# A change to a kernel

A Trainium2 kernel in Tile for eight cores. Each change is traced through the code before it is run; then its result is given, and at the end why.

## The inputs

From the reference program:

~~~python
kernel_name = 'mk_vit_tower_d1_tok_img256_r4_7624f6'
~~~

The reference program's inputs, by name, type and shape, before any split over the cores:

~~~text
x: bfloat16 [4, 64, 64, 64]
L0_tok_conv1_w: bfloat16 [16, 64]
L0_tok_conv1_b: bfloat16 [16]
L0_tok_bn_gamma: bfloat16 [16]
L0_tok_bn_beta: bfloat16 [16]
L0_tok_bn_mean: bfloat16 [16]
L0_tok_bn_var: bfloat16 [16]
L0_tok_conv2_w: bfloat16 [9, 16]
L0_tok_conv2_b: bfloat16 [9]
L0_attn_Wq: bfloat16 [64, 64]
L0_attn_bq: bfloat16 [64]
L0_attn_Wk: bfloat16 [64, 64]
L0_attn_bk: bfloat16 [64]
L0_attn_Wv: bfloat16 [64, 64]
L0_attn_bv: bfloat16 [64]
L0_attn_Wo: bfloat16 [64, 64]
L0_attn_bo: bfloat16 [64]
L0_ffn_gate_w: bfloat16 [64, 8]
L0_ffn_gate_b: bfloat16 [8]
L0_ffn_w1: bfloat16 [8, 64, 256]
L0_ffn_b1: bfloat16 [8, 256]
L0_ffn_w2: bfloat16 [8, 256, 64]
L0_ffn_b2: bfloat16 [8, 64]
~~~

## The kernel

This version passes the check below.

~~~python
import numpy as np
import ml_dtypes
import concourse.bass as bass
import concourse.tile as tile
from concourse import mybir
from concourse.libnrt import PhysicalAddress, logical_to_physical_core_id
from concourse.replica_groups import get_dma_mask_from_physical
F32 = mybir.dt.float32
BF = mybir.dt.bfloat16
AF = mybir.ActivationFunctionType
OP = mybir.AluOpType
AX = mybir.AxisListType
ET = mybir.EngineType
G = [list(range(8))]
BIG = 1.0e20
CAP = 2560
def input_shard_spec():
    return {"x": (("core_a", "core_b"), None, None, None)}
def _route(arm, r):
    me = arm.logical
    p = logical_to_physical_core_id(me - me % 8 + r, arm.node_id_4)
    q = PhysicalAddress.from_phys(p)
    return q.pnc, q.rid, get_dma_mask_from_physical(int(arm) % 128, p)
def _mask_between(arm, src, dst):
    base = arm.logical - arm.logical % 8
    a = logical_to_physical_core_id(base + src, arm.node_id_4)
    b = logical_to_physical_core_id(base + dst, arm.node_id_4)
    return get_dma_mask_from_physical(a, b)
def _consts():
    p = np.arange(128)
    ident = np.eye(128, dtype=np.float32)
    key = (p % 32) * 4 + p // 32
    lt = (key[:, None] < key[None, :]).astype(np.float32)
    bdiag = (p[:, None] // 32 == p[None, :] // 32).astype(np.float32)
    tie = np.zeros((128, 128), np.float32)
    tie[:, 0:8] = 8 - np.arange(8)[None, :]
    tie[0:8, 8:16] = np.eye(8)
    tie[0:8, 16:24] = -BIG * (1 - np.eye(8))
    tie[0, 32] = 1.0
    cen = np.eye(128, dtype=np.float32)
    cen[63, 0:64] -= 1.0
    cen[127, 64:128] -= 1.0
    sel = np.zeros((2, 64, 4, 2, 64), np.float32)
    for e in range(8):
        sel[:, e, e // 2, e % 2, :] = 1.0
    spread = np.zeros((128, 128), np.float32)
    for o in range(17):
        spread[o, o::32] = 1.0
    return np.concatenate([ident, bdiag, spread, tie, lt, cen, sel.reshape(128, 512)], axis=1).astype(ml_dtypes.bfloat16)
def kernel(tc, ins, outs):
    nc = tc.nc
    V, S, T, P = nc.vector, nc.scalar, nc.tensor, nc.gpsimd
    mm = T.matmul
    out = outs[0]
    cst_d = nc.inline_tensor(_consts(), name="cst_d")
    before = (np.arange(8)[None, :] < np.arange(8)[:, None]).astype(np.float32)
    bef_d = nc.inline_tensor(before.astype(ml_dtypes.bfloat16), name="bef_d")
    with (
        tc.sbuf_pool(name="sb", bufs=1) as sb,
        tc.sbuf_pool(name="wk", bufs=2) as wk,
        tc.psum_pool(name="ps", bufs=1) as ps,
    ):
        def t(shape, dt, name):
            return sb.tile(shape, dt, name=name)
        def psS():
            return ps.tile([128, 1024], F32, name="Sx", tag="S", bufs=2)
        def psH(shape=(128, 512), dt=F32):
            return ps.tile(list(shape), dt, name="Hx", tag="H", bufs=2)
        UY = ps.tile([128, 1024], F32, name="UY")
        region = tc.manual_schedule(engines={ET.PE, ET.Activation, ET.DVE, ET.Pool, ET.SP})
        region.__enter__()
        S.preload_act_table_set("natural_log_exp_and_others")
        xin = ins["x"]
        xc = t([64, 4, 2, 512], BF, "xc")
        xcv = xin[0].rearrange("c (q g r) w -> c q g (r w)", q=4, g=2)
        xo = t([128, 18, 64], BF, "xo")
        par = t([32, 14], BF, "par")
        w1T = t([64, 32], BF, "w1T")
        cst = t([128, 1280], BF, "cst")
        V.memset(w1T[:], 0.0)
        V.memset(par[:], 0.0)
        V.memset(par[:, 0:1], 1.0)
        V.memset(par[:, 4:5], 1.0)
        warm = t([128, 512], BF, "warm")
        V.memset(warm[:], 0.0)
        V.memset(xo[0:32, 0:1, :], 0.0)
        V.memset(xo[96:128, 17:18, :], 0.0)
        def col(v):
            return v[:].unsqueeze(1)
        nc.sync.dma_start(out=xc[:, :, 0, :], in_=xcv[:, :, 0, :])
        S.dma_start(out=w1T[:, 0:16], in_=ins["L0_tok_conv1_w"].rearrange("o c -> c o"))
        nc.sync.dma_start(out=xc[:, :, 1, :], in_=xcv[:, :, 1, :])
        S.dma_start(out=cst[:, 0:512], in_=cst_d[:, 0:512])
        for k, nm in enumerate(("bn_var", "bn_gamma", "bn_mean", "conv1_b", "bn_beta")):
            (P if k % 2 else S).dma_start(out=par[0:16, k:k + 1], in_=col(ins["L0_tok_" + nm]))
        S.dma_start(out=par[0:16, 5:14], in_=ins["L0_tok_conv2_w"].rearrange("k o -> o k"))
        P.dma_start(out=par[16:17, 5:14], in_=ins["L0_tok_conv2_b"][:].unsqueeze(0))
        pid = nc.sync.partition_id()
        chan = bass.ds((pid % 2) * 32, 32)
        for q in range(4):
            lo, hi = q * 16 - 1, q * 16 + 17
            a, b = max(lo, 0), min(hi, 64)
            nc.sync.dma_start(
                out=xo[q * 32:q * 32 + 32, a - lo:a - lo + b - a, :],
                in_=xin[0, chan, a:b, :])
        wqkv = t([64, 3, 64], BF, "wqkv")
        bqkv = t([64, 3, 1], BF, "bqkv")
        for k, nm in enumerate("qkv"):
            nc.sync.dma_start(out=wqkv[:, k, :], in_=ins["L0_attn_W" + nm][:, :])
            P.dma_start(out=bqkv[:, k, :], in_=col(ins["L0_attn_b" + nm]))
        wo = t([64, 64], BF, "wo")
        nc.sync.dma_start(out=wo[:], in_=ins["L0_attn_Wo"][:, :])
        bo_bc = t([128, 64], BF, "bo_bc")
        nc.sync.dma_start(out=bo_bc[:], in_=ins["L0_attn_bo"][:].unsqueeze(0).to_broadcast([128, 64]))
        ident = cst[:, 0:128]
        bdiag = cst[:, 128:256]
        tie = cst[:, 384:392]
        nc.sync.dma_start(out=cst[:, 512:1280], in_=cst_d[:, 512:1280])
        lt = cst[:, 512:640]
        cen = cst[:, 640:768]
        sel = cst[:, 768:1280].rearrange("p (k m) -> p k m", k=4)
        gw = t([128, 8], BF, "gw")
        for h in range(2):
            nc.sync.dma_start(out=gw[64 * h:64 * h + 64], in_=ins["L0_ffn_gate_w"][:, :])
        w1 = t([128, 4, 256], BF, "w1")
        w1s = t([128, 4, 256], BF, "w1s")
        w1v = ins["L0_ffn_w1"].rearrange("(k e) d f -> e d k f", e=2)
        b1v = ins["L0_ffn_b1"].rearrange("(k e) f -> e k f", e=2)
        for h in range(2):
            nc.sync.dma_start(out=w1[64 * h:64 * h + 64], in_=w1v[h])
        w2 = t([128, 2, 8, 64], BF, "w2")
        for c in range(2):
            nc.sync.dma_start(out=w2[:, c], in_=ins["L0_ffn_w2"][:, c * 128:c * 128 + 128, :].rearrange("e f d -> f e d"))
        b2p = t([128, 64], BF, "b2p")
        P.memset(b2p[:], 0.0)
        nc.sync.dma_start(out=b2p[0:8, :], in_=ins["L0_ffn_b2"][:, :])
        bef = t([128, 8], BF, "bef")
        nc.sync.dma_start(out=bef[:], in_=bef_d[bass.ds(pid, 1), :].to_broadcast([128, 8]))
        eps = t([128, 1], F32, "eps")
        V.memset(eps[:], 1e-5)
        Yt = t([128, 16, 66], BF, "Yt")
        V.memset(Yt[:, :, 0:1], 0.0)
        V.memset(Yt[:, :, 65:66], 0.0)
        ones = t([128, 128], BF, "ones")
        P.memset(ones[:], 1.0)
        nhalf = t([128, 16], F32, "nhalf")
        V.memset(nhalf[:], -0.5)
        e0 = t([64, 1], F32, "e0")
        xx = t([128, 2, 2, 512], BF, "xx")
        xkv = [xx[:, g, 0, :].rearrange("p (t w) -> p t w", w=64) for g in range(2)]
        for g in range(2):
            V.memset(xkv[g][:, :, 63:64], 1.0)
        wrm = psS()
        for k in range(8):
            mm(wrm[:, (k % 2) * 512:(k % 2) * 512 + 512], warm[:, 0:128], warm[:], start=True, stop=True)
        spf = t([32, 128], F32, "spf")
        V.tensor_copy(spf[:], cst[0:32, 256:384])
        lnp = t([32, 4], F32, "lnp")
        S.activation(lnp[:, 2:3], par[:, 0:1], AF.Ln, bias=eps[0:32])
        S.activation(lnp[:, 3:4], lnp[:, 2:3], AF.Exp, scale=-0.5)
        tb = t([32, 1], F32, "tb")
        V.tensor_sub(tb[:], par[:, 3:4], par[:, 2:3])
        V.tensor_mul(lnp[:, 0:1], lnp[:, 3:4], par[:, 1:2])
        V.scalar_tensor_tensor(lnp[:, 1:2], tb[:], lnp[:, 0:1], par[:, 4:5], op0=OP.mult, op1=OP.add)
        psb = psH()
        mm(psb[:, 0:2], spf[:], lnp[:, 0:2], start=True, stop=True)
        pc2 = psH()
        mm(pc2[:, 0:9], cst[0:32, 256:384], par[:, 5:14], start=True, stop=True)
        sbias = t([128, 2], F32, "sbias")
        V.tensor_copy(sbias[:], psb[:, 0:2])
        c2s = t([128, 9], F32, "c2s")
        V.tensor_copy(c2s[:], pc2[:, 0:9])
        stat = t([128, 9, 128], BF, "stat")
        pconv = psS()
        for g in range(2):
            for q in range(4):
                mm(pconv[q * 32:q * 32 + 32, g * 512:g * 512 + 512], w1T[:], xc[:, q, g, :],
                   start=True, stop=True, tile_position=(0, q * 32))
        for g in range(2):
            S.activation(Yt[:, g * 8:g * 8 + 8, 1:65],
                         pconv[:, g * 512:g * 512 + 512].rearrange("p (r w) -> p r w", w=64),
                         AF.Relu, bias=sbias[:, 1:2], scale=sbias[:, 0:1])
        for i in range(3):
            V.tensor_tensor(stat[:, 3 * i:3 * i + 3, :], c2s[:, 3 * i:3 * i + 3].unsqueeze(2).to_broadcast([128, 3, 128]),
                            bdiag.unsqueeze(1).to_broadcast([128, 3, 128]), op=OP.mult)
        V.tensor_copy(e0[:], cst[0:64, 0:1])
        hps = [UY[:, 0:512], UY[:, 512:1024]]
        hv = [hps[k].rearrange("p (t w) -> p t w", w=64) for k in range(2)]
        TAPS = ((0, 1), (2, 5), (3, 4), (6, 7), (8,))
        wds, prs = {}, {}
        def wd_mm(n):
            g, taps = n // 5, TAPS[n % 5]
            wds[n] = psS()
            for z, k in enumerate(taps):
                j = k % 3
                mm(wds[n][:, z * 512:z * 512 + 512], stat[:, k, :],
                   Yt[:, 8 * g:8 * g + 8, 2 - j:66 - j], start=True, stop=True)
        def xrow(g, k):
            i = k // 3
            return xo[:, i + 8 * g:i + 8 * g + 8, :].rearrange("p r w -> p (r w)")
        def inv_mul(n):
            g, m = n // 5, n % 5
            taps = TAPS[m]
            wd = wds.pop(n)
            pr = wk.tile([128, 2, 8, 64], BF, name="pr", bufs=6)
            prs[n] = pr
            prf = pr[:].rearrange("p z r w -> p z (r w)")
            if m in (0, 2, 3):
                wb = wk.tile([128, 2, 512], BF, name="wb")
                S.activation(wb[:].rearrange("p z f -> p (z f)"), wd[:], AF.Copy)
                if m == 2:
                    P.tensor_tensor(prf[:, 0], xrow(g, taps[0]), wb[:, 0], op=OP.mult)
                    V.tensor_tensor(prf[:, 1], xrow(g, taps[1]), wb[:, 1], op=OP.mult)
                else:
                    V.tensor_tensor(prf, xrow(g, taps[0]).unsqueeze(1).to_broadcast([128, 2, 512]), wb[:], op=OP.mult)
            else:
                for z, k in enumerate(taps):
                    V.tensor_tensor(prf[:, z], xrow(g, k), wd[:, z * 512:z * 512 + 512], op=OP.mult)
        def inv_acc(g, k, pr, start=False, stop=False):
            j = k % 3
            ho = hv[g]
            if j == 1:
                mm(ho, ident, pr, start=start, stop=stop, skip_group_check=True)
            elif j == 0:
                mm(ho[:, :, 1:64], ident, pr[:, :, 0:63], start=start, stop=stop, skip_group_check=True)
            else:
                mm(ho[:, :, 0:63], ident, pr[:, :, 1:64], start=start, stop=stop, skip_group_check=True)
        def inv_step(n):
            g, m = n // 5, n % 5
            inv_mul(n)
            if m == 3:
                V.tensor_tensor(prs[n][:], prs[n][:], prs[n - 3][:], op=OP.add)
            if n + 2 < 10:
                wd_mm(n + 2)
            if m == 2:
                inv_acc(g, 4, prs[n][:, 1], start=True)
            if m == 3:
                inv_acc(g, 2, prs[n - 2][:, 0])
                inv_acc(g, 5, prs[n - 2][:, 1])
            if m == 4:
                inv_acc(g, 3, prs[n - 2][:, 0])
        def inv_end(g):
            inv_acc(g, 6, prs[5 * g + 3][:, 0])
            inv_acc(g, 7, prs[5 * g + 3][:, 1])
            inv_acc(g, 8, prs[5 * g + 4][:, 0], stop=True)
        h0b = t([128, 16, 64], F32, "h0b")
        hsb = t([128, 16, 64], F32, "hsb")
        xcq = t([128, 8, 64], F32, "xcq")
        lnt = {}
        def ln_stats(g):
            st = t([128, 8, 6], F32, f"st{g}")
            for k in range(8):
                V.bn_stats(st[:, k, :], hps[g][:, k * 64:k * 64 + 64])
            ms, d, va, rs, nm, lv = (t([128, 8], F32, f"{x}{g}") for x in ("ms", "dl", "va", "rs", "nm", "lv"))
            V.tensor_sub(d[:], st[:, :, 1], st[:, :, 4])
            V.tensor_add(va[:], st[:, :, 2], st[:, :, 5])
            V.scalar_tensor_tensor(d[:], d[:], 0.25, d[:], op0=OP.mult, op1=OP.mult)
            V.scalar_tensor_tensor(va[:], va[:], 1.0 / 64.0, d[:], op0=OP.mult, op1=OP.add)
            S.activation(lv[:], va[:], AF.Ln, bias=eps[:])
            S.activation(rs[:], lv[:], AF.Exp, scale=-0.5)
            V.tensor_add(ms[:], st[:, :, 1], st[:, :, 4])
            V.scalar_tensor_tensor(xcq[:, 4:8], ms[:, 4:8].unsqueeze(2).to_broadcast([128, 4, 64]), -0.5, hv[g][:, 4:8, :], op0=OP.mult, op1=OP.add)
            V.scalar_tensor_tensor(nm[:], ms[:], -0.5, rs[:], op0=OP.mult, op1=OP.mult)
            V.tensor_tensor(xkv[g][:, 4:8, 0:63], xcq[:, 4:8, 0:63], rs[:, 4:8].unsqueeze(2).to_broadcast([128, 4, 63]), op=OP.mult)
            for k in range(4):
                S.activation(xkv[g][:, k, 0:63], hv[g][:, k, 0:63], AF.Identity, bias=nm[:, k:k + 1], scale=rs[:, k:k + 1])
        def keep_h(g):
            S.activation(hsb[:, 8 * g:8 * g + 8, :], hv[g], AF.Copy)
            P.tensor_tensor(h0b[:, 8 * g:8 * g + 8, :], hsb[:, 8 * g:8 * g + 8, :], bo_bc[:].unsqueeze(1).to_broadcast([128, 8, 64]), op=OP.add)
        qT = t([128, 16, 128], BF, "qT")
        qTv = qT[:].rearrange("p (u h) k -> p h u k", h=2)
        xTv = [xx[:, g, 1, :].rearrange("p (u k) -> p u k", k=128) for g in range(2)]
        def turn(g):
            ptx = psH((128, 1024), BF)
            for u in range(4):
                T.transpose(ptx[:, u * 128:u * 128 + 128], xx[:, g, 0, u * 128:u * 128 + 128], ident)
            V.tensor_copy(xx[:, g, 1, :], ptx[:, 0:512])
        def query(g):
            for h in range(2):
                pq = psH()
                mm(pq[:], aT[64 * h:64 * h + 64, :], xTv[g][64 * h:64 * h + 64], start=True, stop=True)
                o, i = qTv[:, h, 4 * g:4 * g + 4, :], pq[:].rearrange("p (u k) -> p u k", k=128)
                if h:
                    S.activation(o, i, AF.Copy)
                else:
                    V.tensor_copy(o, i)
        xx2 = t([128, 2, 2, 512], BF, "xx2")
        def swap(g):
            with tc.collective(replica_groups=G, shared_outs=[xx2[:, g]], sems=1, stream=f"x{g}") as cc:
                for arm in tc.SwitchCoreId([ET.Pool]):
                    pnc, rid, msk = _route(arm, arm.logical % 8 ^ 1)
                    cc.remote_dma(xx2[:, g], xx[:, g], remote_sem=cc.sems[0], pid=pnc, routing_id=rid, dma_engine_mask=msk)
                cc.wait_inc(cc.sems[0], bin(msk).count("1"), acquire=[xx2[:, g]])
        def XK(s, q):
            return (xx, xx2)[s][:, q // 8, 0, (q % 8) * 64:(q % 8) * 64 + 64]
        def XT(s, u):
            return (xx, xx2)[s][:, u // 4, 1, (u % 4) * 128:(u % 4) * 128 + 128]
        wf = t([64, 3, 64], F32, "wf")
        wkm = t([64, 64], F32, "wkm")
        aT = t([128, 128], BF, "aT")
        wov = t([128, 65], BF, "wov")
        mq = t([128, 2], BF, "mq")
        def weights_qk():
            P.tensor_tensor(wf[:], wqkv[:], wqkv[:, :, 63:64].to_broadcast([64, 3, 64]), op=OP.subtract)
            P.tensor_copy(wkm[:], wf[:, 1, :])
            P.tensor_copy(wf[:, 0, 63:64], bqkv[:, 0, :])
            P.tensor_copy(wkm[:, 63:64], bqkv[:, 1, :])
            P.tensor_copy(wf[:, 2, 63:64], bqkv[:, 2, :])
            pw = psH()
            for h in range(2):
                for c in range(2):
                    mm(pw[64 * h:64 * h + 64, 64 * c:64 * c + 64], wf[:, 0, :], wf[:, 1, :], start=True, stop=True, tile_position=(0, 64 * h))
                mm(pw[64 * h:64 * h + 64, 192:193], wf[:, 0, :], e0[:], start=True, stop=True, tile_position=(0, 64 * h))
                mm(pw[64 * h:64 * h + 64, 193:194], wkm[:], e0[:], start=True, stop=True, tile_position=(0, 64 * h))
            V.tensor_scalar(aT[:], pw[:, 0:128], 0.125, None, op0=OP.mult)
            V.tensor_copy(mq[:], pw[:, 192:194])
        def weights_v():
            pwo = psH((128, 1024), BF)
            T.transpose(pwo[0:64, 0:64], wo[:], ident[0:64, 0:64])
            woT = t([64, 64], F32, "woT")
            V.tensor_copy(woT[:], pwo[0:64, 0:64])
            pv = psH()
            for h in range(2):
                mm(pv[64 * h:64 * h + 64, 0:64], wf[:, 2, :], woT[:], start=True, stop=True, tile_position=(0, 64 * h))
            V.tensor_copy(wov[:, 0:64], pv[:, 0:64])
            V.tensor_copy(wov[0:64, 64:65], cst[0:64, 63:64])
            V.tensor_copy(wov[64:128, 64:65], cst[64:128, 127:128])
        gws = t([128, 8], BF, "gws")
        def weights_ffn():
            for n in range(2):
                pf1 = psH()
                mm(pf1[:], cen, w1[:, 2 * n:2 * n + 2, :], start=True, stop=True)
                V.tensor_copy(w1s[:, 2 * n:2 * n + 2, :], pf1[:].rearrange("p (k f) -> p k f", k=2))
            for h in range(2):
                nc.sync.dma_start(out=w1s[64 * h + 63:64 * h + 64], in_=b1v[h:h + 1])
            pgw = psH()
            mm(pgw[:, 0:8], cen, gw[:], start=True, stop=True)
            V.tensor_copy(gws[0:64], pgw[0:64, 0:8])
            gwh = t([128, 8], BF, "gwh")
            V.tensor_copy(gwh[64:128], pgw[64:128, 0:8])
            V.tensor_tensor(gws[64:128], pgw[64:128, 0:8], gwh[64:128], op=OP.subtract)
            nc.sync.dma_start(out=gws[63:64], in_=ins["L0_ffn_gate_b"][:].unsqueeze(0))
        rmask = t([128, 16], F32, "rmask")
        def row_mask():
            pm = [psH(), psH()]
            for k in range(16):
                h = k % 2
                mm(pm[h][:, (k // 2) * 2:(k // 2) * 2 + 2], XT(0, k // 2)[64 * h:64 * h + 64], mq[64 * h:64 * h + 64, :], start=True, stop=True)
            msk2 = t([128, 16, 2], F32, "msk2")
            for h in range(2):
                V.tensor_scalar(msk2[:].rearrange("p (u h) c -> p h u c", h=2)[:, h],
                                pm[h][:, 0:16].rearrange("p (u c) -> p u c", c=2), 0.0, None, op0=OP.not_equal)
            V.tensor_mul(rmask[:], msk2[:, :, 0], msk2[:, :, 1])
        h1 = t([128, 16, 64], F32, "h1")
        ysc = t([128, 16, 64], F32, "ysc")
        oneh = t([128, 16, 2, 64], BF, "oneh")
        lm = t([128, 16, 8], F32, "lm")
        P.memset(oneh[:], 0.0)
        cum = t([128, 17, 8], F32, "cum")
        P.memset(cum[:, 0, :], 0.0)
        allc = t([128, 8, 8], BF, "allc")
        cnt = t([128, 8], BF, "cnt")
        gate = t([128, 16], F32, "gate")
        def send_counts():
            V.tensor_copy(cnt[:], cum[:, 16, :])
            with tc.collective(replica_groups=G, shared_outs=[allc[:]], sems=1, stream="y") as cc:
                inc = cc.remote_dma_broadcast_einops(allc[:], cnt[:], remote_sem=cc.sems[0], repeat="R p f -> S p R f")
                cc.wait_inc(cc.sems[0], inc, acquire=[allc[:]])
        def keep():
            ex = t([128, 16, 8], F32, "ex")
            S.activation(ex[:], lm[:], AF.Exp)
            sm = t([128, 16], F32, "sm")
            sc = t([128, 16], F32, "sc")
            V.tensor_reduce(sm[:], ex[:], axis=AX.X, op=OP.add)
            V.reciprocal(sc[:], sm[:])
            offs = t([128, 8, 8], BF, "offs")
            V.tensor_tensor(offs[:], allc[:], bef[:].unsqueeze(2).to_broadcast([128, 8, 8]), op=OP.mult)
            pp = psH()
            mm(pp[:, 0:8], lt, cnt[:], start=True, stop=False)
            for r in range(8):
                mm(pp[:, 0:8], ones[:], offs[:, r, :], start=False, stop=(r == 7))
            kp = t([128, 16, 8], F32, "kp")
            V.tensor_tensor(kp[:], cum[:, 1:17, :], pp[:, 0:8].unsqueeze(1).to_broadcast([128, 16, 8]), op=OP.add)
            V.scalar_tensor_tensor(kp[:], kp[:], float(CAP), oneh[:, :, 0, 0:8], op0=OP.is_le, op1=OP.mult)
            V.tensor_reduce(gate[:], kp[:], axis=AX.X, op=OP.add)
            V.tensor_mul(gate[:], gate[:], sc[:])
        blocks = [(0, 2), (2, 4), (6, 4), (10, 4), (14, 2)]
        steps = []
        for b, (t0, nt) in enumerate(blocks):
            kt = 8 // nt
            grp = []
            for s in range(2):
                for u in range(0, 8, kt // 2):
                    grp.append([(s, h, u + k) for k in range(kt // 2) for h in range(2)])
            for n, keys in enumerate(grp):
                steps.append((b, n, len(grp), keys))
        NS = len(steps)
        sts, pts = {}, {}
        UYv = UY[:].rearrange("p (r c) -> p r c", r=2)
        def qk_ops(g):
            b, n, N, keys = steps[g]
            t0, nt = blocks[b]
            w = nt * 128
            st = psS()
            sts[g] = st
            def pair(k2):
                for c in range(2):
                    for h in range(2):
                        s, hh, u = keys[2 * k2 + h]
                        kk = h * (len(keys) // 2) + k2
                        mm(st[64 * c:64 * c + 64, kk * w:kk * w + w], XT(s, u)[64 * h:64 * h + 64, 64 * c:64 * c + 64],
                           qT[64 * h:64 * h + 64, t0:t0 + nt, :], start=True, stop=True, tile_position=(64 * h, 64 * c))
            for k2 in range(len(keys) // 2):
                pair(k2)
        def emit_exp(g):
            pt = wk.tile([128, 1024], BF, name="pt", bufs=6)
            S.activation(pt[:], sts.pop(g)[:], AF.Exp)
            pts[g] = pt
        def emit_pv(g):
            b, n, N, keys = steps[g]
            t0, nt = blocks[b]
            w = nt * 128
            pt = pts.pop(g)
            nk = len(keys)
            for k2 in range(nk // 2):
                for c in range(2):
                    s, h, u = keys[2 * k2 + c]
                    kk = c * (nk // 2) + k2
                    for r in range(2):
                        mm(UYv[64 * c:64 * c + 64, r, 0:w], XK(s, 2 * u + h)[64 * r:64 * r + 64],
                           pt[64 * r:64 * r + 64, kk * w:kk * w + w],
                           start=(n == 0 and k2 == 0), stop=(n == N - 1 and k2 == nk // 2 - 1),
                           tile_position=(64 * r, 64 * c), skip_group_check=True)
        x2b = [t([128, 4, 2, 64], BF, f"x2b{k}") for k in range(2)]
        for o in x2b:
            P.memset(o[:, :, :, 63:64], 1.0)
        clk = {"now": 0.0, "dve": 0.0, "act": 0.0, "pe": 0.0}
        def dv(cost, after=0.0):
            clk["dve"] = max(clk["dve"], clk["now"], after) + cost
            return clk["dve"]
        def pe(cost):
            clk["pe"] = max(clk["pe"], clk["now"]) + cost
            return clk["pe"] + 0.1
        def evac(o, i, cols, fast):
            if fast:
                S.activation(o, i, AF.Copy)
                return clk["pe"] + 0.25 + cols / 1200
            V.tensor_copy(o, i)
            return dv(0.065 + cols / 960, clk["pe"] + 0.1)
        tail = []
        def EE():
            return V if tail else P
        def chain(b):
            t0, nt = blocks[b]
            tl = slice(t0, t0 + nt)
            nn = slice(0, nt)
            N = nt * 128
            uc = wk.tile([128, 2, N], BF, name="uc", tag="uc")
            if tail:
                S.activation(uc[:, 0], UYv[:, 0, 0:N], AF.Copy)
                V.tensor_copy(uc[:, 1], UYv[:, 1, 0:N])
                dv(0.07 + N / 960)
            else:
                V.tensor_copy(uc[:], UYv[:, :, 0:N])
                dv(0.07 + 2 * N / 960, clk["pe"] + 0.1)
            yield clk["dve"] + 0.1, 0.3
            pa = psH()
            pav = pa[:, 0:nt * 65].rearrange("p (t w) -> p t w", w=65)
            for k in range(nt):
                for r in range(2):
                    mm(pav[:, k, :], uc[:, r, k * 128:k * 128 + 128], wov[:], start=(r == 0), stop=(r == 1))
            pe(0.05 + nt * 0.07)
            rz = wk.tile([128, 4], F32, name="rz")
            V.reciprocal(rz[:, nn], pav[:, :, 64])
            V.tensor_mul(rz[:, nn], rz[:, nn], rmask[:, tl])
            V.tensor_tensor(h1[:, tl, :], pav[:, :, 0:64], rz[:, nn].unsqueeze(2).to_broadcast([128, nt, 64]), op=OP.mult)
            V.tensor_tensor(h1[:, tl, :], h1[:, tl, :], h0b[:, tl, :], op=OP.add)
            st = wk.tile([128, 4, 6], F32, name="stb")
            for k in range(nt):
                V.bn_stats(st[:, k, :], h1[:, t0 + k, :])
            mean = wk.tile([128, 4], F32, name="meanb")
            var = wk.tile([128, 4], F32, name="varb")
            d = wk.tile([128, 4], F32, name="db")
            rs = wk.tile([128, 4], F32, name="rsb")
            xc = wk.tile([128, 4, 64], F32, name="xcen")
            EE().tensor_tensor(d[:, nn], st[:, nn, 1], st[:, nn, 4], op=OP.subtract)
            EE().tensor_tensor(var[:, nn], st[:, nn, 2], st[:, nn, 5], op=OP.add)
            EE().tensor_tensor(d[:, nn], d[:, nn], d[:, nn], op=OP.mult)
            EE().tensor_scalar(d[:, nn], d[:, nn], 0.25, 1e-5, op0=OP.mult, op1=OP.add)
            EE().tensor_scalar(var[:, nn], var[:, nn], 1.0 / 64.0, None, op0=OP.mult)
            EE().tensor_tensor(var[:, nn], var[:, nn], d[:, nn], op=OP.add)
            if tail:
                lnv = wk.tile([128, 4], F32, name="lnv")
                S.activation(lnv[:, nn], var[:, nn], AF.Ln)
                S.activation(rs[:, nn], lnv[:, nn], AF.Exp, scale=-0.5)
            else:
                P.tensor_tensor(rs[:, nn], var[:, nn], nhalf[:, nn], op=OP.pow)
            V.tensor_tensor(mean[:, nn], st[:, nn, 1], st[:, nn, 4], op=OP.add)
            V.scalar_tensor_tensor(xc[:, nn], mean[:, nn].unsqueeze(2).to_broadcast([128, nt, 64]), -0.5, h1[:, tl, :], op0=OP.mult, op1=OP.add)
            x2 = x2b[b % 2]
            EE().tensor_tensor(x2[:, nn, 0, 0:63], xc[:, nn, 0:63], rs[:, nn].unsqueeze(2).to_broadcast([128, nt, 63]), op=OP.mult)
            EE().tensor_copy(x2[:, nn, 1, 0:63], x2[:, nn, 0, 0:63])
            dv(0.35 + nt * 0.33, clk["pe"] + 0.1)
            yield clk["dve"] + (0.5 if tail else 2.0 + nt * 0.2), 0.3
            pt = psH((128, 1024), BF)
            for k in range(nt):
                T.transpose(pt[:, k * 128:k * 128 + 128], x2[:, k].rearrange("p a w -> p (a w)"), ident)
            pe(0.05 + nt * 0.07)
            x2T = wk.tile([128, 512], BF, name="x2T", bufs=3)
            yield evac(x2T[:, 0:N], pt[:, 0:N], N, tail) + 0.1, 0.15
            while b > 0 and b - 1 not in gated:
                yield clk["now"] + 0.1, 0.2
            gated.add(b)
            pg = psH()
            pgv = pg[:, 0:nt * 8].rearrange("p (t e) -> p t e", e=8)
            for k in range(nt):
                mm(pgv[:, k, :], x2T[:, k * 128:k * 128 + 128], gws[:], start=True, stop=True)
            pe(nt * 0.04)
            mx = wk.tile([128, 4], F32, name="mx")
            V.tensor_reduce(mx[:, nn], pgv, axis=AX.X, op=OP.max)
            V.tensor_tensor(lm[:, tl], pgv, mx[:, nn].unsqueeze(2).to_broadcast([128, nt, 8]), op=OP.subtract)
            eq = wk.tile([128, 4, 8], F32, name="eq")
            V.scalar_tensor_tensor(eq[:, nn], lm[:, tl], 0.0, tie.unsqueeze(1).to_broadcast([128, nt, 8]), op0=OP.is_equal, op1=OP.mult)
            V.tensor_reduce(mx[:, nn], eq[:, nn], axis=AX.X, op=OP.max)
            V.tensor_tensor(oneh[:, tl, 0, 0:8], eq[:, nn], mx[:, nn].unsqueeze(2).to_broadcast([128, nt, 8]), op=OP.is_equal)
            EE().tensor_copy(oneh[:, tl, 1, 0:8], oneh[:, tl, 0, 0:8])
            dv(0.5 + nt * 0.02, clk["pe"] + 0.1)
            for k in range(t0, t0 + nt):
                EE().tensor_tensor(cum[:, k + 1, :], cum[:, k, :], oneh[:, k, 0, 0:8], op=OP.add)
            if b == len(blocks) - 1:
                send_counts()
            yield clk["dve"] + 0.1, 0.3
            pt = psH((128, 1024), BF)
            for k in range(nt):
                T.transpose(pt[:, k * 128:k * 128 + 128], oneh[:, t0 + k].rearrange("p a w -> p (a w)"), ident)
            pe(0.05 + nt * 0.07)
            ohT = wk.tile([128, 512], BF, name="ohT", bufs=3)
            yield evac(ohT[:, 0:N], pt[:, 0:N], N, tail) + 0.1, 0.25, 2
            xm = wk.tile([128, 4, 512], BF, name="xm", bufs=3)
            for k2 in range(2):
                oh = [psH(), psH()]
                for c in range(2):
                    for h in range(2):
                        mm(oh[h][64 * c:64 * c + 64, 0:N], sel[64 * h:64 * h + 64, 2 * k2 + h, 64 * c:64 * c + 64], ohT[64 * h:64 * h + 64, 0:N],
                           start=True, stop=True, tile_position=(64 * h, 64 * c))
                pe(N / 1950)
                for h in range(2):
                    V.tensor_tensor(xm[:, 2 * k2 + h, 0:N], x2T[:, 0:N], oh[h][:, 0:N], op=OP.mult)
                    dv(0.065 + N / 960, clk["pe"] + 0.1)
                yield clk["dve"] - (0.5 if k2 == 0 else 0.0), 0.27 if k2 == 0 else N / 975, 2 if k2 == 0 else 1
            hs = wk.tile([128, 2, 512], BF, name="hs", bufs=3)
            for f in range(2):
                ph = psH()
                for k in range(4):
                    mm(ph[:, 0:N], w1s[:, k, f * 128:f * 128 + 128], xm[:, k, 0:N], start=(k == 0), stop=(k == 3))
                    if k == 1:
                        pe(N / 975)
                        hold.add(b)
                        yield clk["now"], N / 975
                        hold.discard(b)
                pe(N / 975)
                if tail:
                    S.activation(hs[:, f, 0:N], ph[:, 0:N], AF.Relu)
                else:
                    V.tensor_scalar(hs[:, f, 0:N], ph[:, 0:N], 0.0, None, op0=OP.max)
                    dv(0.065 + N / 960, clk["pe"] + 0.1)
                yield clk["now"] if f == 0 else clk["dve"] + 0.1, N / 975 if f == 0 else 0.53
            ym = wk.tile([128, 4, 8, 64], BF, name="ym", bufs=3)
            for q in range(nt):
                py = psH()
                for f in range(2):
                    mm(py[:], hs[:, f, q * 128:q * 128 + 128], w2[:, f], start=(f == 0), stop=(f == 1))
                pe(0.53)
                V.tensor_tensor(ym[:, q], py[:].rearrange("p (e d) -> p e d", e=8), oneh[:, t0 + q, 0, 0:8].unsqueeze(2).to_broadcast([128, 8, 64]), op=OP.mult)
                dv(0.6, clk["pe"] + 0.1)
                EE().tensor_tensor(ym[:, q, 0:4], ym[:, q, 0:4], ym[:, q, 4:8], op=OP.add)
                EE().tensor_tensor(ym[:, q, 0:2], ym[:, q, 0:2], ym[:, q, 2:4], op=OP.add)
                EE().tensor_tensor(ym[:, q, 0], ym[:, q, 0], ym[:, q, 1], op=OP.add)
                if q < nt - 1:
                    yield clk["dve"] - 0.65, 0.53
            yield clk["dve"] + (0.2 if tail else 0.9), 0.15
            pb = psH()
            for q in range(nt):
                mm(pb[:, q * 64:q * 64 + 64], ohT[:, q * 128:q * 128 + 128], b2p[:], start=True, stop=True)
            pe(0.15)
            V.tensor_tensor(ysc[:, tl, :], ym[:, nn, 0, :], pb[:, 0:nt * 64].rearrange("p (t w) -> p t w", w=64), op=OP.add)
            dv(0.065 + nt * 0.067)
        chains = []
        gated = set()
        hold = set()
        def pump(lead, budget, switch):
            on = False
            for c in sorted(chains, key=lambda c: (c[0] in gated, c[0])):
                while True:
                    if hold - {c[0]} and c[4] > 1:
                        break
                    extra = 0.0 if on else switch
                    if c[2] > clk["now"] + lead or max(clk["pe"], clk["now"]) + c[3] + extra > clk["now"] + budget:
                        break
                    clk["pe"] = max(clk["pe"], clk["now"]) + extra
                    on = on or c[3] > 0
                    try:
                        r = next(c[1])
                        c[2], c[3], c[4] = r[0], r[1], r[2] if len(r) > 2 else 1
                    except StopIteration:
                        chains.remove(c)
                        break
        def start(b):
            gen = chain(b)
            r = next(gen)
            chains.append([b, gen, r[0], r[1], 1])
        STEP = 0.93
        first1 = min(g for g in range(NS) if steps[g][3][0][2] >= 4)
        wd_mm(0)
        wd_mm(1)
        for n in range(5):
            inv_step(n)
        inv_step(5)
        inv_end(0)
        weights_qk()
        ln_stats(0)
        inv_step(6)
        inv_step(7)
        turn(0)
        query(0)
        inv_step(8)
        qk_ops(0)
        emit_exp(0)
        inv_step(9)
        qk_ops(1)
        emit_exp(1)
        inv_end(1)
        ln_stats(1)
        for g in range(2, first1):
            qk_ops(g)
            emit_exp(g)
        turn(1)
        query(1)
        keep_h(0)
        keep_h(1)
        weights_v()
        row_mask()
        if True:
            held = []
            for g in range(NS):
                b, n, N, keys = steps[g]
                clk["now"] = g * STEP
                if g + 1 < NS:
                    if g + 1 >= first1:
                        qk_ops(g + 1)
                        emit_exp(g + 1)
                    pe(0.3)
                if g == first1 - 1:
                    swap(0)
                    swap(1)
                if g == first1 + 1:
                    weights_ffn()
                if g > 0:
                    held.append(g - 1)
                if not (b > 0 and 1 <= n <= 2) and g >= first1:
                    for p in held:
                        emit_pv(p)
                        pe(0.27)
                    held = []
                if n == 0 and b > 0:
                    start(b - 1)
                pump(0.6, 1.5, 0.22)
            emit_pv(NS - 1)
            clk["now"] = NS * STEP
            pe(0.2)
            tail.append(1)
            start(len(blocks) - 1)
            while chains:
                pump(0.0, 0.8, 0.1)
                clk["now"] += 0.1
        region.__exit__(None, None, None)
        ob = t([128, 16, 64], BF, "ob")
        keep()
        V.tensor_tensor(ysc[:], ysc[:], gate[:].unsqueeze(2).to_broadcast([128, 16, 64]), op=OP.mult)
        V.tensor_tensor(ob[:], ysc[:], h1[:], op=OP.add)
        every = t([128, 8, 1024], BF, "every")
        obf = ob[:].rearrange("p t w -> p (t w)")
        with tc.collective(replica_groups=G, shared_outs=[every[:]], sems=1, stream="z") as cc:
            for arm in tc.SwitchCoreId([ET.Pool]):
                r = arm.logical % 8
                if r:
                    pnc, rid, msk = _route(arm, 0)
                    cc.remote_dma(every[:, r, :], obf, remote_sem=cc.sems[0], pid=pnc, routing_id=rid, dma_engine_mask=msk)
                else:
                    cc.wait_entry_barrier(synchronizes=[every[:]])
                    cc.wait_inc(cc.sems[0], sum(bin(_mask_between(arm, k, 0)).count("1") for k in range(1, 8)), acquire=[every[:]])
        ov = out.rearrange("b (h c q r) w -> q c (b h) (r w)", h=2, c=32, q=4)
        with tc.If(nc.partition_id() == 0):
            for r in range(8):
                eng = nc.sync if r % 2 else nc.scalar
                eng.dma_start(out=ov[:, :, r], in_=every[:, r, :] if r else obf)
~~~

## The check

Each version is built for the chip and then run in the instruction-level simulator with its race detector on. The run must end, and the outputs must be finite and agree with the reference within bounds. A version can fail by a data race, a semaphore race, a deadlock, NaN or inf, wrong values, a read of memory that it has not written, or a refusal by the build. The simulator fills memory that was never written with NaN and refuses most reads of bytes that still belong to an earlier tile. Tile gives a tile its slot at its first write; tiles of one tag take their slots in the order in which the code first writes them, while other ready work may be reordered; a deadlock over slots is found when the kernel is built.

## Change 1, to the kernel above

~~~diff
--- before.py
+++ after.py
@@ -151,7 +151,7 @@
         for g in range(2):
             V.memset(xkv[g][:, :, 63:64], 1.0)
         wrm = psS()
-        for k in range(8):
+        for k in range(16):
             mm(wrm[:, (k % 2) * 512:(k % 2) * 512 + 512], warm[:, 0:128], warm[:], start=True, stop=True)
         spf = t([32, 128], F32, "spf")
         V.tensor_copy(spf[:], cst[0:32, 256:384])
@@ -186,11 +186,13 @@
         V.tensor_copy(e0[:], cst[0:64, 0:1])
         hps = [UY[:, 0:512], UY[:, 512:1024]]
         hv = [hps[k].rearrange("p (t w) -> p t w", w=64) for k in range(2)]
-        TAPS = ((0, 1), (2, 5), (3, 4), (6, 7), (8,))
+        TAPS = ((0, 1), (2,), (3, 4), (5,), (6, 7), (8,))
         wds, prs = {}, {}
         def wd_mm(n):
-            g, taps = n // 5, TAPS[n % 5]
-            wds[n] = psS()
+            if n >= 12:
+                return
+            g, taps = n // 6, TAPS[n % 6]
+            wds[n] = psS() if len(taps) == 2 else psH()
             for z, k in enumerate(taps):
                 j = k % 3
                 mm(wds[n][:, z * 512:z * 512 + 512], stat[:, k, :],
@@ -199,25 +201,28 @@
             i = k // 3
             return xo[:, i + 8 * g:i + 8 * g + 8, :].rearrange("p r w -> p (r w)")
         def inv_mul(n):
-            g, m = n // 5, n % 5
+            g, m = n // 6, n % 6
             taps = TAPS[m]
             wd = wds.pop(n)
             pr = wk.tile([128, 2, 8, 64], BF, name="pr", bufs=6)
             prs[n] = pr
             prf = pr[:].rearrange("p z r w -> p z (r w)")
-            if m in (0, 2, 3):
-                wb = wk.tile([128, 2, 512], BF, name="wb")
-                S.activation(wb[:].rearrange("p z f -> p (z f)"), wd[:], AF.Copy)
-                if m == 2:
-                    P.tensor_tensor(prf[:, 0], xrow(g, taps[0]), wb[:, 0], op=OP.mult)
-                    V.tensor_tensor(prf[:, 1], xrow(g, taps[1]), wb[:, 1], op=OP.mult)
-                else:
-                    V.tensor_tensor(prf, xrow(g, taps[0]).unsqueeze(1).to_broadcast([128, 2, 512]), wb[:], op=OP.mult)
+            if len(taps) == 1:
+                V.tensor_tensor(prf[:, 0], xrow(g, taps[0]), wd[:], op=OP.mult)
+                return
+            wb = wk.tile([128, 2, 512], BF, name="wb", bufs=3)
+            S.activation(wb[:].rearrange("p z f -> p (z f)"), wd[:], AF.Copy)
+            if m == 2:
+                P.tensor_tensor(prf[:, 0], xrow(g, taps[0]), wb[:, 0], op=OP.mult)
+                V.tensor_tensor(prf[:, 1], xrow(g, taps[1]), wb[:, 1], op=OP.mult)
             else:
-                for z, k in enumerate(taps):
-                    V.tensor_tensor(prf[:, z], xrow(g, k), wd[:, z * 512:z * 512 + 512], op=OP.mult)
-        def inv_acc(g, k, pr, start=False, stop=False):
+                V.tensor_tensor(prf, xrow(g, taps[0]).unsqueeze(1).to_broadcast([128, 2, 512]), wb[:], op=OP.mult)
+            if m == 4:
+                V.tensor_tensor(pr[:], pr[:], prs[n - 4][:], op=OP.add)
+        def inv_acc(g, k, start=False, stop=False):
             j = k % 3
+            m = [m for m in range(6) if k in TAPS[m]][0]
+            pr = prs[6 * g + m][:, TAPS[m].index(k)]
             ho = hv[g]
             if j == 1:
                 mm(ho, ident, pr, start=start, stop=stop, skip_group_check=True)
@@ -226,23 +231,23 @@
             else:
                 mm(ho[:, :, 0:63], ident, pr[:, :, 1:64], start=start, stop=stop, skip_group_check=True)
         def inv_step(n):
-            g, m = n // 5, n % 5
+            g, m = n // 6, n % 6
             inv_mul(n)
+            wd_mm(n + 4)
+            if m == 0 and g == 1:
+                inv_acc(0, 8, stop=True)
+            if m == 2:
+                inv_acc(g, 2, start=True)
             if m == 3:
-                V.tensor_tensor(prs[n][:], prs[n][:], prs[n - 3][:], op=OP.add)
-            if n + 2 < 10:
-                wd_mm(n + 2)
-            if m == 2:
-                inv_acc(g, 4, prs[n][:, 1], start=True)
-            if m == 3:
-                inv_acc(g, 2, prs[n - 2][:, 0])
-                inv_acc(g, 5, prs[n - 2][:, 1])
+                inv_acc(g, 4)
             if m == 4:
-                inv_acc(g, 3, prs[n - 2][:, 0])
-        def inv_end(g):
-            inv_acc(g, 6, prs[5 * g + 3][:, 0])
-            inv_acc(g, 7, prs[5 * g + 3][:, 1])
-            inv_acc(g, 8, prs[5 * g + 4][:, 0], stop=True)
+                inv_acc(g, 5)
+                inv_acc(g, 3)
+            if m == 5:
+                inv_acc(g, 6)
+                inv_acc(g, 7)
+                if g == 1:
+                    inv_acc(1, 8, stop=True)
         h0b = t([128, 16, 64], F32, "h0b")
         hsb = t([128, 16, 64], F32, "hsb")
         xcq = t([128, 8, 64], F32, "xcq")
@@ -611,25 +616,25 @@
             chains.append([b, gen, r[0], r[1], 1])
         STEP = 0.93
         first1 = min(g for g in range(NS) if steps[g][3][0][2] >= 4)
-        wd_mm(0)
-        wd_mm(1)
-        for n in range(5):
+        first1 = min(g for g in range(NS) if steps[g][3][0][2] >= 4)
+        for n in range(4):
+            wd_mm(n)
+        for n in range(7):
             inv_step(n)
-        inv_step(5)
-        inv_end(0)
-        weights_qk()
+            if n == 3:
+                weights_qk()
         ln_stats(0)
-        inv_step(6)
         inv_step(7)
+        inv_step(8)
         turn(0)
+        inv_step(9)
         query(0)
-        inv_step(8)
+        inv_step(10)
         qk_ops(0)
         emit_exp(0)
-        inv_step(9)
+        inv_step(11)
         qk_ops(1)
         emit_exp(1)
-        inv_end(1)
         ln_stats(1)
         for g in range(2, first1):
             qk_ops(g)
~~~

### Trace

1. Hunks in order.
 - Warm-up loop 8 to 16 matmuls into `wrm` (tag S, 2 buffers of 4 KiB per partition, two banks each).
 - `TAPS` becomes six groups per half, so twelve steps; `wd_mm` gives two-tap groups a `psS()` and one-tap groups a `psH()` (tag H, 2 buffers, one bank each), and returns for n >= 12.
 - `inv_mul`: one-tap groups are multiplied straight from PSUM; two-tap groups go through `wb`, now 3 buffers; the add of taps 0/1 into 6/7 moves here (m == 4).
 - `inv_acc` finds its own `pr`; the opening tap is now 2 and tap 8 closes.
 - `inv_step` prefetches `wd_mm(n + 4)`; `inv_end` is gone.
 - Driver: four prefetches, then steps 0 to 6 with `weights_qk()` after step 3; `turn(0)` after step 8, `query(0)` after step 9. `first1` is computed twice.

2. Warm-up. k = 0..15 writes halves 0 and 1 alternately, each with `start=True, stop=True`, inside 1024 columns. All are on PE and nothing reads `wrm`. Closed.

3. Shapes. One tap: `wds[n][:, 0:512]` on a [128, 512] fp32 tile is exactly one 2 KiB bank. The multiply `V.tensor_tensor(prf[:, 0], xrow(g, taps[0]), wd[:], op=OP.mult)` has one PSUM input and one SBUF input, [128, 512] each, which the Trainium skill's limit of one PSUM tensor input for VectorE allows. For m = 0 and 4 the broadcast `xrow` needs both taps in one row: 0,1 share i = 0 and 6,7 share i = 2. Legal.

4. Does starting with tap 2 lose column 63? `inv_acc(g, 2, start=True)` has j = 2 and writes `ho[:, :, 0:63]` only. The Trainium skill's PSUM page says that a first matmul clears the written bits of the whole 2 KiB bank in the quadrants it writes. Column 63 therefore stays clear until tap 4 (j = 1, the full `ho`), which overwrites there and adds elsewhere. Tap 5 then adds to 0:63, tap 3 to 1:64, and so on. Each half has its own bank, `UY[:, 0:512]` or `UY[:, 512:1024]`. The sum is right.

5. Are all nine taps counted? The add at m = 4 joins `prs[n - 4]`, which is m = 0: tap 0 to 6 (both j = 0) and tap 1 to 7 (both j = 1). Taps 2, 4, 5, 3, 6, 7 follow in steps m = 2..5. Tap 8 of half 0 goes out in step 6 (`m == 0 and g == 1`), before `ln_stats(0)`; tap 8 of half 1 goes out in step 11, before `ln_stats(1)`. Complete.

6. `pr` has 6 buffers. Step 0's tile is last read by the add in step 4, before step 6. Step 2's is read by tap 4 in step 3 and tap 3 in step 4, before step 8. Step 5's is read by tap 8 in step 6, before step 11. Every last reader precedes the reuse in code. `wb` grows by 2 KiB per partition; the growth is small.

7. Tag S. wd0 and wd2 hold the two slots after the prefetch. Step 0 reads wd0 by the ScalarE copy, then `wd_mm(4)` takes its slot; step 2 reads wd2, then wd6; step 4 then wd8; step 6 then wd10. Step 8 reads wd8 and prefetches 12, which returns; step 10 reads wd10. `qk_ops(0)` comes after step 10, so a slot is free. Closed.

8. Tag H by the same hand run. `psb` and `pc2` are read into `sbias` and `c2s` before. Prefetch: wd1, wd3 occupy both slots. Step 1: `inv_mul(1)` frees wd1, `wd_mm(5)` (5 % 6 = 5, tap 8 alone) takes it. Step 3: `inv_mul(3)` frees wd3, `wd_mm(7)` (7 % 6 = 1, tap 2 alone) takes it. After step 3 both H slots hold wd5 and wd7, and neither has been read. Their readers are `inv_mul(5)` in step 5 and `inv_mul(7)` in step 7.

9. What runs between? `if n == 3: weights_qk()` does `pw = psH()`, a third H tile. Its first write, the matmul into `pw[64 * h:..., 64 * c:...]`, must wait until wd5 is released, that is until VectorE has run the multiply of step 5. Can that multiply run first? In the code order of VectorE, `V.tensor_scalar(aT[:], pw[:, 0:128], ...)` and `V.tensor_copy(mq[:], pw[:, 192:194])` stand before it, and both read `pw`. So PE's `pw` matmul waits for VectorE's step 5 multiply, and that multiply stands behind the `aT` instruction, which waits for PE. This is a cycle if the order is kept.

10. Is the order kept? The whole stretch lies in `tc.manual_schedule(engines={ET.PE, ET.Activation, ET.DVE, ET.Pool, ET.SP})`, which names both PE and DVE; its implementation is not printed. The kernel is written as if code order holds there: `hold` in `pump` stops other chains while a `ph` slot is open. ScalarE and VectorE queues are strict FIFO and matmuls stay in program order, so a fixed issue order cannot undo the cycle. Were VectorE's list free to be reordered, the step 5 multiply could go ahead and free wd5. The name and the set of engines speak against that.

11. Did the earlier code have this? There all `wd` tiles were S, and `weights_qk` met an H pool with only `psb` and `pc2`, both read. The new H use by one-tap groups creates the conflict.

12. The same pattern again: step 7 prefetches wd11 into H, so after step 8 wd9 and wd11 are both unread. `turn(0)` then opens `ptx = psH(...)`, and its `V.tensor_copy(xx[:, g, 1, :], ptx[:, 0:512])` stands before `inv_mul(9)`. A second cycle. At `query(0)` only wd11 is unread; one slot is free and its `pq` tiles are copied out one after the other, so that place can proceed if any free slot is handed out.

13. Weighing. The arithmetic, the bits, `pr` and tag S hold. The H tag needs three live tiles in two slots at `weights_qk()`, and again at `turn(0)`, with the releasing VectorE reads placed after VectorE reads of the blocked tile. Under the fixed order this is certain on every run and would be found as a slot deadlock at build. The remaining doubt is whether the region fixes VectorE's order. The forecast is a deadlock at `pw`.

Verdict before the run: it deadlocks (chance of passing: 6 in 100).

### Result

The version deadlocked.

~~~text
concourse.bass_interp.DeadlockException: Deadlock detected!
Tile Hx_294 (needed by I-295, InstMatmult from kernel.py::317) is waiting for a slot of tag 'H' of pool 'ps' (bufs=2); all of that tag's slots are held by Hx_273, Hx_286.
If the tiles on a line above must be live at the same time, raise bufs= for their tag or give some of them another tag.
Core 0, ins I-296, InstMatmult from kernel.py::317 deadlocked waiting for instruction I-295, InstMatmult from kernel.py::317 to start in instruction I-296
Core 0, ins I-297, InstMatmult from kernel.py::318 deadlocked waiting for instruction I-296, InstMatmult from kernel.py::317 to start in instruction I-297
Core 0, ins I-297, InstMatmult from kernel.py::318 deadlocked waiting for instruction I-295, InstMatmult from kernel.py::317 to start in instruction I-297
Core 0, ins I-298, InstMatmult from kernel.py::319 deadlocked waiting for instruction I-296, InstMatmult from kernel.py::317 to start in instruction I-298
Core 0, ins I-298, InstMatmult from kernel.py::319 deadlocked waiting for instruction I-295, InstMatmult from kernel.py::317 to start in instruction I-298
Core 0, ins I-298, InstMatmult from kernel.py::319 deadlocked waiting for instruction I-297, InstMatmult from kernel.py::318 to start in instruction I-298
Core 0, ins I-299, InstMatmult from kernel.py::317 deadlocked waiting for instruction I-296, InstMatmult from kernel.py::317 to start in instruction I-299
Core 0, ins I-299, InstMatmult from kernel.py::317 deadlocked waiting for instruction I-298, InstMatmult from kernel.py::319 to start in instruction I-299
Core 0, ins I-299, InstMatmult from kernel.py::317 deadlocked waiting for instruction I-297, InstMatmult from kernels/tile_own_5
~~~

## Trying a fix

Steps 8 and 9 found this: `Hx_294` is `pw`, blocked at I-295 on line 317; `Hx_273` and `Hx_286` are wd5 and wd7. Step 12 names the second place, `turn(0)`. Deferring wd7 and wd11 supplies the missing slot at both places.

~~~diff
--- before.py
+++ after.py
@@ -234,5 +234,6 @@
             g, m = n // 6, n % 6
             inv_mul(n)
-            wd_mm(n + 4)
+            if n not in (3, 7):
+                wd_mm(n + 4)
             if m == 0 and g == 1:
                 inv_acc(0, 8, stop=True)
@@ -624,4 +625,5 @@
             if n == 3:
                 weights_qk()
+                wd_mm(7)
         ln_stats(0)
         inv_step(7)
@@ -630,4 +632,5 @@
         inv_step(9)
         query(0)
+        wd_mm(11)
         inv_step(10)
         qk_ops(0)
~~~

At `weights_qk()` only wd5 is unread, at `turn(0)` only wd9, so `pw` and `ptx` each find a slot. wd7 follows the reads of `pw`; wd11 follows `query(0)` and precedes step 11. No tile or byte is added. The remaining risk is a fault that the deadlock hid, such as tap 4 meeting set and clear bits in one matmul; the rules for those bits allow it. Chance of passing: 88 in 100.

The patched version passed the check.

The run confirms that the program now builds and passes; the patched version was not run on a chip. It cures the fault: fewer H tiles are unread when `pw` and `ptx` are requested. No run tested the deferral of wd11 alone, so its need rests on the trace's step 12. Given up is part of the prefetch distance for wd7 and wd11. Calling `inv_step(9)` before `turn(0)` would also mend the second place.

## Why change 1 failed

The deciding rule, from the section on the check and the message, is that a tile needs a free slot of its tag at its first write. A slot that is held frees only after its tile's last use, here a VectorE multiply that stands behind a read of the requested tile.

Before the change the same `pw = psH()` was safe, because every `wd` used tag S and only `psb` and `pc2`, both already read, had used H.

On a chip. The build stops while the instructions are being ordered, so no program exists and nothing reaches a chip.

The trace in hindsight. The cause was reached; steps 8 and 9 decided it by counting the H slots and following VectorE's order.

Step 10 has a false detail: "`hold` in `pump` stops other chains". The code has `if hold - {c[0]} and c[4] > 1: break`, so only chains with `c[4]` above 1 are stopped. The trace's doubt whether VectorE's order is fixed there rested on the unprinted `manual_schedule`. The result settles it for this place: step 5's multiply did not go ahead.

Step 12's second cycle, with wd9 and wd11 unread when `turn(0)` opens `ptx`, follows from the code but was not reported; the build stopped at the first. The patched version does not have it, since `wd_mm(11)` now follows `query(0)`.

To carry over. When a change moves prefetched tiles into another PSUM tag, count at every later request for that tag the tiles already written but not yet read. Where engine order is kept, as in this manually scheduled region, a request is stuck if every slot is held by a tile with a read still to come that must wait for the requested tile. Here such a read stands, on the same engine, behind the reads of the requested tile.
